# A change to a kernel

A Trainium2 kernel in raw Bass. Each change is traced through the code before it is run; then its result is given, and at the end why.

## The inputs

From the reference program:

~~~python
kernel_name = 'mk_rec_standalone_d1_rec_r8_79e6eb'
_drawn_inputs = setup_inputs
def setup_inputs(seed: int=0):
    np.random.seed(seed)
    _w = jnp.asarray
    def _rec_inputs():
        import jax
        import jax.numpy as jnp
        _rk = jax.random.key(seed)
        r_x = jax.random.randint(jax.random.fold_in(_rk, 1), (1024, 32), 0, 1000, jnp.int32)
        return r_x
    r_x = _rec_inputs()
    def _L0_rec_setup():
        import jax, jax.numpy as jnp
        import numpy as np
        F = 32
        V = 1000
        D = 64
        B = 1024
        P = F * (F - 1) // 2
        IN = F * D + P
        H1, H2, OUT = (1024, 512, 1000)
        key = jax.random.key(seed)
        ks = jax.random.split(key, 8)
        x = jax.random.randint(ks[0], (B, F), 0, V)
        emb_tables = jax.random.normal(ks[1], (F, V, D), dtype=jnp.float32) * 0.05
        W1 = jax.random.normal(ks[2], (IN, H1), dtype=jnp.float32) * (1.0 / np.sqrt(IN))
        b1 = jnp.zeros((H1,), dtype=jnp.float32)
        W2 = jax.random.normal(ks[3], (H1, H2), dtype=jnp.float32) * (1.0 / np.sqrt(H1))
        b2 = jnp.zeros((H2,), dtype=jnp.float32)
        W3 = jax.random.normal(ks[4], (H2, OUT), dtype=jnp.float32) * (1.0 / np.sqrt(H2))
        b3 = jnp.zeros((OUT,), dtype=jnp.float32)
        return {'x': x, 'emb_tables': emb_tables, 'W1': W1, 'b1': b1, 'W2': W2, 'b2': b2, 'W3': W3, 'b3': b3}
    _L0_rec_all = _L0_rec_setup()
    _L0_rec_in = {k: v for k, v in _L0_rec_all.items() if k in ('emb_tables', 'W1', 'b1', 'W2', 'b2', 'W3', 'b3')}
    del _L0_rec_all
    return {'r_x': r_x, 'L0_rec_emb_tables': _L0_rec_in['emb_tables'], 'L0_rec_W1': _L0_rec_in['W1'], 'L0_rec_b1': _L0_rec_in['b1'], 'L0_rec_W2': _L0_rec_in['W2'], 'L0_rec_b2': _L0_rec_in['b2'], 'L0_rec_W3': _L0_rec_in['W3'], 'L0_rec_b3': _L0_rec_in['b3']}
def setup_inputs(seed=0):
    import zlib
    import numpy as np
    out = dict(_drawn_inputs(seed))
    spreads = {'L0_rec_b1': (0.0, 0.384), 'L0_rec_b2': (0.0, 0.312), 'L0_rec_b3': (0.0, 0.1)}
    factors = {'L0_rec_emb_tables': 5.513, 'L0_rec_W1': 5.502}
    for name, (base, spread) in spreads.items():
        noise = np.random.default_rng([zlib.crc32(name.encode()), seed]).standard_normal(out[name].shape)
        drawn = base * np.exp(spread * noise) if base else spread * noise
        out[name] = jnp.asarray(drawn.astype(out[name].dtype))
    for name, factor in factors.items():
        out[name] = (out[name] * factor).astype(out[name].dtype)
    return out
~~~

## The kernel

This version passes the check below. Lines that stand in the diff are not repeated here, as marked.

~~~python
import concourse.bass as bass
from concourse import mybir
from contextlib import ExitStack
P = 128
B, F, V, D = 1024, 32, 1000, 64
H1, H2, OUT = 1024, 512, 1000
NB = 256
# ... lines 8 to 14 stand in the diff
OT = 125
RAWS = 4
RING = 4
XRING = 16
# ... lines 19 to 82 stand in the diff
    def grams_before(*item):
        return sum(o[0] == "gram" for o in ITEMS[:ITEMS.index(item)])
    def outs_before(item):
        return sum(ITEMS.index(o) < ITEMS.index(item) for o in OUTS)
    gd = nc.dram_tensor("gram_scratch", [4 * F, F, QB], fp32, kind="Internal").ap()
    ctx = ExitStack()
    with ctx:
        def sb(name, shape, dt):
            return ctx.enter_context(nc.sbuf_tensor(name, shape, dt))
        def pb(name, shape, dt):
            return ctx.enter_context(nc.psum_tensor(name, shape, dt))
        def sem(name):
            return ctx.enter_context(nc.semaphore(name))
        xi = sb("xi", [P, BLOCKS * BT, F], i32)
# ... lines 97 to 107 stand in the diff
        dg = sb("dg", [P, F, QB], fp32)
# ... lines 109 to 115 stand in the diff
        h2hi = sb("h2hi", [P, H2 // P, NB], fp32r)
# ... lines 117 to 124 stand in the diff
        s_const = sem("s_const")
# ... lines 126 to 132 stand in the diff
        s_used = sem("s_used")
        s_t = sem("s_t")
        s_xlo = sem("s_xlo")
        s_zeven = sem("s_zeven")
        s_zodd = sem("s_zodd")
        s_gram = sem("s_gram")
        s_dga = sem("s_dga")
# ... lines 140 to 149 stand in the diff
        s_h2hi = sem("s_h2hi")
        s_h2lo = sem("s_h2lo")
        s_sig = sem("s_sig")
        s_out = [sem(f"s_out{j}") for j in range(2)]
# ... lines 154 to 159 stand in the diff
            if kind == "pair":
# ... lines 161 to 175 stand in the diff
        def dg_of(g, c):
            return dg[F * c:F * (c + 1), :, :].rearrange("p j (t q) -> p j t q", t=BT)[:, :, :, 8 * g:8 * g + 8]
        @block.sync
        def _(sp):
            def load(u):
                if u >= len(STEPS):
                    return
# ... lines 183 to 201 stand in the diff
                    sp.wait_ge(s_dga, GROUPS * (n + 1))
                    sp.wait_ge(s_dgv, GROUPS * (n + 1))
                    sp.dma_start(gd, dg[:]).then_inc(s_gdw, 16)
                if kind == "move":
                    sp.wait_ge(s_gdw, 16 * (n + 1))
# ... lines 207 to 213 stand in the diff
                        sp.dma_start(gc[F * kk:F * (kk + 1) - 1, :, :, :].rearrange("i c s q -> i c (s q)"),
                                     src).then_inc(s_gc, 16)
                if kind == "out":
                    j = k[0]
                    sp.wait_ge(s_sig, 4 * n + j + 1)
                    sp.dma_start(out.rearrange("(s p) b -> p s b", p=OT)[:, 2 * j:2 * j + 2, n * NB:(n + 1) * NB],
                                 res[:, j % 2, :].rearrange("p (s b) -> p s b", s=2)).then_inc(s_out[j % 2], 16)
            for j in range(2):
                sp.wait_ge(s_out[j], 32 * BLOCKS)
# ... lines 223 to 246 stand in the diff
                    return
                w = width(STEPS[u][0])
# ... lines 249 to 262 stand in the diff
                    for c in range(2):
                        last = nc.scalar.copy(dg_of(g, c), gram_diagonal(g, c))
                    last.then_inc(s_dga, 1)
            def pairs_hi(n):
                act.wait_ge(s_gc, 64 * (n + 1))
                if n > 0:
                    act.wait_ge(s_used, used_after("pair", n - 1, CROSS - 1))
                nc.scalar.copy(gchi[:].rearrange("p s (t c q) -> p (s t) c q", t=BT, c=4),
# ... lines 271 to 281 stand in the diff
                    act.wait_ge(s_h2lo, 2 * n)
                for i in range(2):
                    j = 2 * bank + i
                    nc.scalar.activation(h2f[:, j, :], l2p[:, bank, NB * i:NB * (i + 1)], ACT.Relu,
                                         bias=b2s[:, j:j + 1]).then_inc(s_h2f, 1)
            def outputs(n, j):
                act.wait_ge(s_used, used_after("l3", n, j))
                if 2 * n + j // 2 > 0:
                    act.wait_ge(s_out[j % 2], 16 * (2 * n + j // 2))
                for i in range(2):
                    last = nc.scalar.activation(res[:, j % 2, NB * i:NB * (i + 1)],
                                                l2p[0:OT, j % 2, NB * i:NB * (i + 1)], ACT.Sigmoid,
                                                bias=b3s[:, 2 * j + i:2 * j + i + 1])
                last.then_inc(s_sig, 1)
# ... lines 296 to 303 stand in the diff
                    if n > 0:
                        act.wait_ge(s_gdw, 16 * n)
                    gram_copies(n)
                if kind == "pairs":
                    pairs_hi(n)
                if kind == "h1":
                    h1_out(n)
                if kind == "h2":
                    h2_out(n, k[0])
                if kind == "out":
                    outputs(n, k[0])
        @block.vector
        def _(dve):
            dve.wait_ge(s_x, 16)
# ... lines 318 to 324 stand in the diff
                w = width(STEPS[u][0])
# ... lines 326 to 341 stand in the diff
                    dve.wait_ge(s_gram, GROUPS * n + g + 1)
                    for c in range(2, 4):
                        last = nc.vector.tensor_copy(dg_of(g, c), gram_diagonal(g, c))
                    last.then_inc(s_dgv, 1)
            def pairs_lo(n):
                dve.wait_ge(s_gchi, n + 1)
                nc.vector.tensor_tensor(gclo[:].rearrange("p s (t c q) -> p (s t) c q", t=BT, c=4),
                                        gc[:].rearrange("p c s (t q) -> p (s t) c q", t=BT),
                                        gchi[:].bitcast(fp32).rearrange("p s (t c q) -> p (s t) c q", t=BT, c=4),
                                        ALU.subtract).then_inc(s_gclo, 1)
            def split(full, hi, lo, j, full_at, hi_sem, hi_at, lo_sem):
                two = slice(2 * j, 2 * j + 2)
                dve.wait_ge(*full_at)
                nc.vector.tensor_copy(hi[:, two, :], full[:, two, :]).then_inc(hi_sem, 1)
                dve.wait_ge(hi_sem, hi_at)
                nc.vector.tensor_tensor(lo[:, two, :], full[:, two, :], hi[:, two, :].bitcast(fp32),
                                        ALU.subtract).then_inc(lo_sem, 1)
            def h1_split(n):
# ... lines 360 to 366 stand in the diff
                split(h2f, h2hi, h2lo, j, (s_h2f, 4 * n + 2 * j + 2), s_h2hi, 2 * n + j + 1, s_h2lo)
# ... lines 368 to 375 stand in the diff
                    if n > 0:
                        dve.wait_ge(s_gdw, 16 * n)
                    gram_copies(n)
                if kind == "pairs":
                    pairs_lo(n)
                if kind == "h1":
                    h1_split(n)
                if kind == "h2":
# ... lines 384 to 411 stand in the diff
                    if g >= 2:
                        pe.wait_ge(s_dga, GROUPS * n + g - 1)
                        pe.wait_ge(s_dgv, GROUPS * n + g - 1)
                    for q in range(8):
                        for h in range(2):
                            for t in range(BT):
                                zq = z[D * t:D * (t + 1), 8 * g + q, 2 * h:2 * h + 2, :].rearrange("d c f -> d (c f)")
                                last = nc.tensor.matmul(misc[D * h:D * (h + 1), 2 * (g % 2) + t, D * q:D * (q + 1)],
                                                        zq, zq, start=True, stop=True)
# ... lines 421 to 435 stand in the diff
            def layer2(n, k, slot):
                bank, half = k // 2, k % 2
                if k == 0:
                    if n > 0:
                        pe.wait_ge(s_sig, 4 * n)
                    pe.wait_ge(s_dga, GROUPS * grams_before("l2", n, k))
                    pe.wait_ge(s_dgv, GROUPS * grams_before("l2", n, k))
                for c in range(4):
                    if bank == 0 and c % 2 == 0:
                        pe.wait_ge(s_h1lo, 4 * n + 2 * half + c // 2 + 1)
                    for i in range(2):
                        last = three(l2p[:, bank, NB * i:NB * (i + 1)], slot,
                                     slice(2 * P * c + P * i, 2 * P * c + P * (i + 1)),
                                     h1hi[:, 4 * half + c, :], h1lo[:, 4 * half + c, :],
                                     (half, c, i) == (0, 0, 0), (half, c) == (1, 3))
                return last
            def layer3(n, k, slot):
                if k == 0:
                    pe.wait_ge(s_h2lo, 2 * n + 1)
                if k >= 2:
                    pe.wait_ge(s_sig, 4 * n + k - 1)
                    pe.wait_ge(s_dga, GROUPS * grams_before("l3", n, k))
                    pe.wait_ge(s_dgv, GROUPS * grams_before("l3", n, k))
                for c in range(H2 // P):
                    if (k, c) == (0, 2):
                        pe.wait_ge(s_h2lo, 2 * n + 2)
                    for i in range(2):
                        last = three(l2p[0:OT, k % 2, NB * i:NB * (i + 1)], slot,
                                     slice(2 * OT * c + OT * i, 2 * OT * c + OT * (i + 1)),
                                     h2hi[:, c, :], h2lo[:, c, :], (c, i) == (0, 0), c == 3)
                return last
            for kind, n, *k in ITEMS:
                if kind == "tr":
# ... lines 469 to 479 stand in the diff
                        last = layer3(n, k[0], u % RING)
                    last.then_inc(s_used, 1)
def pair_rows():
    import numpy as np
    rows = np.full((CROSS, P), -1)
    for t in range(CROSS):
        for kk in range(4):
            shift = CROSS * kk + t + 1
            for i in range(F - 1):
                at = (i, i + shift) if i + shift < F else (i + shift - F, i + 1)
                a, b = sorted(2 * (j % KT) + j // KT for j in at)
                rows[t, F * kk + i] = F * D + a * F - a * (a + 1) // 2 + b - a - 1
    return rows
def kernel(r_x, L0_rec_emb_tables, L0_rec_W1, L0_rec_b1, L0_rec_W2, L0_rec_b2, L0_rec_W3, L0_rec_b3):
    import numpy as np
    import concourse.bacc as bacc
    from concourse import mybir as mb
    from concourse.bass_utils import run_bass_kernel_spmd
    w1_in = np.asarray(L0_rec_W1)
# ... lines 499 to 512 stand in the diff
        "b3": np.asarray(L0_rec_b3).reshape(OUT // OT, OT).T,
        "ident": np.eye(P, dtype=np.float32),
    }
    nc = bacc.Bacc("TRN2", target_bir_lowering=False, num_devices=1)
    args = [nc.dram_tensor(k + "_dram", v.shape, mb.dt.from_np(v.dtype), kind="ExternalInput").ap()
            for k, v in arrays.items()]
    out = nc.dram_tensor("out_dram", (OUT, B), mb.dt.float32, kind="ExternalOutput").ap()
    recsys_kernel(nc, *args, out)
    r = run_bass_kernel_spmd(nc, [{k + "_dram": np.ascontiguousarray(v) for k, v in arrays.items()}], core_ids=[0])
    return np.ascontiguousarray(np.asarray(r.results[0]["out_dram"]).T)
~~~

## The check

Each version is built for the chip and then run in the instruction-level simulator with its race detector on. The run must end, and the outputs must be finite and agree with the reference within bounds. A version can fail by a data race, a semaphore race, a deadlock, NaN or inf, wrong values, a read of memory that it has not written, or a refusal by the build. The simulator fills memory that was never written with NaN and refuses most reads of bytes that still belong to an earlier tile. The race detector takes semaphore waits and drains, with what follows from them, as order. Queue order serves between TensorE's matmuls and transposes, except in the row-tile case below; on another engine it does not order a compute instruction's write after an earlier compute instruction's read, whatever the distance. It also counts as data races, when nothing orders them, two engines on one PSUM bank and 32-partition quadrant, reads included; two matmuls from different row tiles of one tiling mode into one bank and quadrant; and two Pool instructions in which different Q7 cores both read or both write the same 16 partitions, the cores being counted from each operand's start partition. A wait on an engine's compute instruction covers its earlier compute instructions. Most reads of SBUF or PSUM bytes last written under another tensor's name are refused, padding included.

## Change 1, to the kernel above

~~~diff
--- before.py
+++ after.py
@@ -8,7 +8,13 @@
 BLOCKS = B // NB
 BT = NB // P
 KT = F * D // P
-KP = KT // 2
+GP = 6
+GT = 2 * GP
+LOOKS = KT - GT
+SLOTS = GP + LOOKS
+VP, VC = 125, 8
+HOTS = 3
+LEAD = 24
 QB = NB // 4
 GROUPS = QB // 16
 CROSS = 4
@@ -19,64 +25,77 @@
 AHEAD = 3
 LOADS_AHEAD = 6
 def schedule():
-    def emb(n, first, last):
-        for k in range(first, last):
+    def emb(n, *tiles):
+        for k in tiles:
             yield ("emb", n, k)
     def l2(n, k):
-        yield ("l2", n, k)
-        if k % 2 == 1:
-            yield ("h2", n, k // 2)
+        if n >= 0:
+            yield ("l2", n, k)
+            if k % 2 == 1:
+                yield ("h2", n, k // 2)
     def l3(n, k):
-        yield ("l3", n, k)
-        yield ("out", n, k)
-    def steps_with_previous(n):
+        if n >= 0:
+            yield ("l3", n, k)
+            yield ("out", n, k)
+    yield ("look", 0, 12)
+    for n in range(BLOCKS):
+        yield ("tr", n, 0)
+        yield from emb(n, 12, 0)
+        yield ("look", n, 13)
+        yield from emb(n, 1)
+        yield from l2(n - 1, 0)
         yield ("tr", n, 1)
-        yield from emb(n, 0, 2)
-        yield from l2(n - 1, 0)
-        for m in range(2, KP):
-            yield ("tr", n, m)
-            yield from (l2(n - 1, m - 1) if m <= 4 else l3(n - 1, m - 5) if m < 7 else emb(n, 11, 12))
-            yield from emb(n, 2 * m - 2, 2 * m if m < KP - 2 else 2 * m - 1) if m < 7 else ()
-    yield ("tr", 0, 0)
-    for n in range(BLOCKS):
-        if n == 0:
-            for m in range(1, KP - 2):
-                yield from emb(n, 2 * m - 2, 2 * m)
-                yield ("tr", n, m)
-            yield ("tr", n, 6)
-            yield from emb(n, 10, 11)
-            yield ("tr", n, 7)
-            yield from emb(n, 11, 12)
-        else:
-            yield from steps_with_previous(n)
+        yield from emb(n, 13)
+        yield from l2(n - 1, 1)
+        yield ("tr", n, 2)
+        yield from emb(n, 2)
+        yield from l2(n - 1, 2)
+        yield ("look", n, 14)
+        yield from emb(n, 3)
+        yield from l2(n - 1, 3)
+        yield ("tr", n, 3)
+        yield from emb(n, 14)
+        yield from l3(n - 1, 0)
+        yield ("look", n, 15)
+        yield from emb(n, 4)
+        yield from l3(n - 1, 1)
+        yield ("tr", n, 4)
+        yield from emb(n, 5)
+        yield from l3(n - 1, 2)
+        yield ("tr", n, 5)
+        yield from emb(n, 15, 6)
         yield ("gram", n)
-        yield from emb(n, 12, 14)
+        yield from emb(n, 7, 8)
         yield ("move", n)
-        if n > 0:
-            yield from l3(n - 1, 2)
-        yield from emb(n, 14, 15)
+        yield from emb(n, 9)
+        yield from l3(n - 1, 3)
+        yield from emb(n, 10)
         yield ("pairs", n)
-        yield from emb(n, 15, 16)
-        yield ("pair", n, 0)
-        yield ("pair", n, 1)
-        yield ("pair", n, 2)
-        yield ("pair", n, 3)
+        yield from emb(n, 11)
+        for k in range(CROSS):
+            yield ("pair", n, k)
         yield ("h1", n)
-        if n > 0:
-            yield from l3(n - 1, 3)
         if n + 1 < BLOCKS:
-            yield ("tr", n + 1, 0)
+            yield ("look", n + 1, 12)
     for k in range(4):
         yield from l2(BLOCKS - 1, k)
     for k in range(4):
         yield from l3(BLOCKS - 1, k)
-def recsys_kernel(nc, x, tables, w1, b1, w2, b2, w3, b3, ident_in, out):
+def gathers_before(h):
+    n, at = divmod(h, 2 * LOOKS)
+    if n == 0:
+        return (0, 0, 4, 8, 18, 24, 28, 32)[at]
+    return min(BLOCKS * 4 * GT, 4 * GT * n + LEAD - 10 + 6 * at)
+def recsys_kernel(nc, x, xt, tables, w1, w2, b2, w3, b3, ident_in, out):
     fp32, fp32r, i32 = mybir.dt.float32, mybir.dt.float32r, mybir.dt.int32
     ALU = mybir.AluOpType
     ACT = mybir.ActivationFunctionType
     ITEMS = list(schedule())
-    STEPS = [item for item in ITEMS if item[0] in ("emb", "pair", "l2", "l3")]
+    STEPS = [item for item in ITEMS if item[0] in ("emb", "pair", "l2", "l3", "look")]
     STEP = {item: u for u, item in enumerate(STEPS)}
+    SLOT = {item: i for i, item in enumerate(item for item in ITEMS if item[0] in ("tr", "look"))}
+    LOOK = {item: i for i, item in enumerate(item for item in ITEMS if item[0] == "look")}
+    LOOKED = list(LOOK)
     OUTS = [item for item in ITEMS if item[0] == "out"]
     def used_after(*item):
         return STEP[item] + 1
@@ -97,11 +116,14 @@
         offs = sb("offs", [P, BLOCKS * BT, F], i32)
         idx = sb("idx", [P, BLOCKS * BT, F], i32)
         ident = sb("ident", [P, P], fp32)
-        b1s = sb("b1s", [P, H1 // P], fp32)
         b2s = sb("b2s", [P, H2 // P], fp32)
         b3s = sb("b3s", [OT, OUT // OT], fp32)
         warm = sb("warm", [OT, 1], fp32)
-        emb = sb("emb", [P, 2, KT, BT, 2 * D], fp32)
+        vali = sb("vali", [P, VC], i32)
+        vals = sb("vals", [P, VC], fp32)
+        xb = sb("xb", [P, 2, 2, NB], i32)
+        hot = sb("hot", [P, HOTS, VC, NB], fp32r)
+        emb = sb("emb", [P, 2, GT, BT, 2 * D], fp32)
         xhi = sb("xhi", [P, XRING, NB], fp32r)
         xlo = sb("xlo", [P, XRING, NB], fp32r)
         z = sb("z", [P, P // 4, 4, F], fp32)
@@ -109,7 +131,6 @@
         gc = sb("gc", [P, 4, CROSS, QB], fp32)
         gchi = sb("gchi", [P, CROSS, NB], fp32r)
         gclo = sb("gclo", [P, CROSS, NB], fp32r)
-        h1f = sb("h1f", [P, H1 // P, NB], fp32)
         h1hi = sb("h1hi", [P, H1 // P, NB], fp32r)
         h1lo = sb("h1lo", [P, H1 // P, NB], fp32r)
         h2f = sb("h2f", [P, H2 // P, NB], fp32)
@@ -117,8 +138,7 @@
         h2lo = sb("h2lo", [P, H2 // P, NB], fp32r)
         res = sb("res", [OT, 2, 2 * NB], fp32)
         wraw = sb("wraw", [P, RAWS, H1], fp32)
-        whi = sb("whi", [P, RING, H1], fp32r)
-        wlo = sb("wlo", [P, RING, H1], fp32r)
+        wsplit = sb("wsplit", [P, RING, 2 * H1], fp32r)
         h1p = pb("h1p", [P, 4, 512], fp32)
         misc = pb("misc", [P, 4, 512], fp32)
         l2p = misc[:, 2:4, :]
@@ -126,7 +146,11 @@
         s_x = sem("s_x")
         s_offs = sem("s_offs")
         s_idx = sem("s_idx")
-        s_emb = [[sem(f"s_emb{i}_{m}") for m in range(KP)] for i in range(2)]
+        s_vali = sem("s_vali")
+        s_vals = sem("s_vals")
+        s_xb = [sem(f"s_xb{i}") for i in range(2)]
+        s_hot = sem("s_hot")
+        s_emb = [[sem(f"s_emb{i}_{m}") for m in range(GP)] for i in range(2)]
         s_raw = [sem(f"s_raw{r}") for r in range(RAWS)]
         s_whi = sem("s_whi")
         s_wlo = sem("s_wlo")
@@ -140,10 +164,9 @@
         s_dgv = sem("s_dgv")
         s_gdw = sem("s_gdw")
         s_gc = sem("s_gc")
-        s_gczero = sem("s_gczero")
+        s_gcones = sem("s_gcones")
         s_gchi = sem("s_gchi")
         s_gclo = sem("s_gclo")
-        s_h1f = sem("s_h1f")
         s_h1hi = sem("s_h1hi")
         s_h1lo = sem("s_h1lo")
         s_h2f = sem("s_h2f")
@@ -154,6 +177,14 @@
         block = ctx.enter_context(nc.Block())
         def width(kind):
             return OUT if kind == "l3" else H1
+        def whi(slot, w=H1):
+            return wsplit[:, slot, 0:w]
+        def wlo(slot, w=H1):
+            return wsplit[:, slot, H1:H1 + w]
+        def table_part(slot, half):
+            return wsplit[0:VP, slot, :].rearrange("p (g h d) -> p g h d", h=2, d=D)[:, :, half, :]
+        def table_raw(u):
+            return wraw[0:VP, u % RAWS, :].rearrange("p (g d) -> p g d", d=D)
         def chunk_in_dram(kind, n, k):
             if kind == "emb":
                 return w1[k]
@@ -161,15 +192,19 @@
                 return w1[KT + k]
             return w2[k] if kind == "l2" else w3[k]
         def two_tiles(m):
-            return slice(2 * m % XRING, 2 * m % XRING + 2)
-        def transposed(m):
-            return misc[:, m % 2, :].rearrange("p (k b) -> p k b", k=2)
-        def by_quad(m, odd, t):
-            half = transposed(m)[D * odd:D * (odd + 1), :, P * t:P * (t + 1)]
+            return slice(2 * m, 2 * m + 2)
+        def bank_of(*item):
+            return misc[:, SLOT[item] % 2, :].rearrange("p (k b) -> p k b", k=2)
+        def by_quad(n, m, odd, t):
+            half = bank_of("tr", n, m)[D * odd:D * (odd + 1), :, P * t:P * (t + 1)]
             return half.rearrange("d k (c q) -> d c q k", c=4)
         def z_of(m, odd, t):
             at = KT * odd + 2 * m
             return z[D * t:D * (t + 1), :, :, at:at + 2].rearrange("d q c k -> d c q k")
+        def quads(half, t):
+            return half[:, P * t:P * (t + 1)].rearrange("d (c q) -> d c q", c=4)
+        def z_of_tile(k, odd, t):
+            return z[D * t:D * (t + 1), :, :, KT * odd + k].rearrange("d q c -> d c q")
         def gram_diagonal(g, c):
             banks = misc[F * c:F * (c + 1), 2 * (g % 2):2 * (g % 2) + 2, :]
             return banks.rearrange("p t (q j) -> p j t q", q=8)[:, F * (c % 2):F * (c % 2 + 1), :, :]
@@ -183,19 +218,36 @@
                 kind, n, k = STEPS[u]
                 if u >= RAWS:
                     sp.wait_ge(s_wlo, u - RAWS + 1)
-                sp.dma_start(wraw[:, u % RAWS, 0:width(kind)],
-                             chunk_in_dram(kind, n, k)).then_inc(s_raw[u % RAWS], 16)
+                if kind == "look":
+                    src = bass.AP(tensor=tables.tensor, offset=2 * k * V * D,
+                                  ap=[[VC * D, VP], [V * D, 2], [1, VC * D]])
+                    sp.dma_start(wraw[0:VP, u % RAWS, :].rearrange("p (f e) -> p f e", f=2),
+                                 src).then_inc(s_raw[u % RAWS], 16)
+                else:
+                    sp.dma_start(wraw[:, u % RAWS, 0:width(kind)],
+                                 chunk_in_dram(kind, n, k)).then_inc(s_raw[u % RAWS], 16)
+            def load_x(i):
+                if i >= len(LOOKED):
+                    return
+                _, n, k = LOOKED[i]
+                if i >= 2:
+                    sp.wait_ge(s_hot, 2 * (i - 1))
+                src = bass.AP(tensor=xt.tensor, offset=2 * k * B + n * NB, ap=[[0, VP], [B, 2], [1, NB]])
+                sp.dma_start(xb[0:VP, i % 2, :, :], src).then_inc(s_xb[i % 2], 16)
             sp.dma_start(xi[:], x).then_inc(s_x, 16)
+            load_x(0)
             load(0)
+            load_x(1)
             sp.dma_start(ident[:], ident_in).then_inc(s_const, 16)
-            sp.dma_start(b1s[:], b1).then_inc(s_const, 16)
             sp.dma_start(b2s[:], b2).then_inc(s_const, 16)
             sp.dma_start(b3s[:], b3).then_inc(s_const, 16)
             for u in range(1, LOADS_AHEAD):
                 load(u)
             for kind, n, *k in ITEMS:
-                if kind in ("emb", "pair", "l2", "l3"):
+                if (kind, n, *k) in STEP:
                     load(STEP[kind, n, k[0]] + LOADS_AHEAD)
+                if kind == "look":
+                    load_x(LOOK[kind, n, k[0]] + 2)
                 if kind == "gram":
                     if n > 0:
                         sp.wait_ge(s_gc, 64 * n)
@@ -207,7 +259,7 @@
                     if n > 0:
                         sp.wait_ge(s_gclo, n)
                     else:
-                        sp.wait_ge(s_gczero, 1)
+                        sp.wait_ge(s_gcones, 1)
                     for kk in range(4):
                         src = bass.AP(tensor=gd.tensor, offset=(CROSS * kk + 1) * QB,
                                       ap=[[(F + 1) * QB, F - 1], [F * F * QB, 4], [1, CROSS * QB]])
@@ -223,24 +275,41 @@
         @block.gpsimd
         def _(pool):
             nc.gpsimd.iota(offs[:], [[0, BLOCKS * BT], [V, F]], base=0, channel_multiplier=0).then_inc(s_offs, 1)
-            pool.wait_ge(s_idx, 1)
-            for n in range(BLOCKS):
-                if n == 1:
+            nc.gpsimd.iota(vali[:], [[1, VC]], base=0, channel_multiplier=VC).then_inc(s_vali, 1)
+            pool.wait_ge(s_vali, 1)
+            nc.gpsimd.tensor_copy(vals[:], vali[:]).then_inc(s_vals, 1)
+            pool.wait_ge(s_vals, 1)
+            def ones(h):
+                i, f = divmod(h, 2)
+                pool.wait_ge(s_xb[i % 2], 16 * (i // 2 + 1))
+                if h >= HOTS:
+                    pool.wait_ge(s_used, used_after(*LOOKED[(h - HOTS) // 2]))
+                for c in range(VC):
+                    last = nc.gpsimd.tensor_scalar(hot[0:VP, h % HOTS, c, :], xb[0:VP, i % 2, f, :],
+                                                   vals[0:VP, c:c + 1], None, ALU.is_equal)
+                last.then_inc(s_hot, 1)
+            made = 0
+            gathers = [(n, k, t, f) for n in range(BLOCKS) for k in range(GT) for t in range(BT) for f in range(2)]
+            for g, (n, k, t, f) in enumerate(gathers):
+                while made < 2 * len(LOOKED) and gathers_before(made) <= g:
+                    ones(made)
+                    made += 1
+                m = k // 2
+                if g == 0:
+                    pool.wait_ge(s_idx, 1)
+                if (n, k, t, f) == (1, 0, 0, 0):
                     pool.wait_ge(s_idx, 2)
-                for m in range(KP):
-                    if n >= 2:
-                        pool.wait_ge(s_t, KP * (n - 2) + m + 1)
-                    for k in (2 * m, 2 * m + 1):
-                        for t in range(BT):
-                            for f in range(2):
-                                nc.gpsimd.indirect_dma_start(
-                                    emb[:, n % 2, k, t, f * D:(f + 1) * D], None, tables,
-                                    bass.IndirectOffsetOnAxis(
-                                        ap=idx[:, BT * n + t, 2 * k + f:2 * k + f + 1], axis=0),
-                                ).then_inc(s_emb[n % 2][m], 16)
+                if n >= 2 and (k % 2, t, f) == (0, 0, 0):
+                    pool.wait_ge(s_t, GP * (n - 2) + m + 1)
+                nc.gpsimd.indirect_dma_start(
+                    emb[:, n % 2, k, t, f * D:(f + 1) * D], None, tables,
+                    bass.IndirectOffsetOnAxis(ap=idx[:, BT * n + t, 2 * k + f:2 * k + f + 1], axis=0),
+                ).then_inc(s_emb[n % 2][m], 16)
+            for h in range(made, 2 * len(LOOKED)):
+                ones(h)
         @block.scalar
         def _(act):
-            act.wait_ge(s_const, 64)
+            act.wait_ge(s_const, 48)
             nc.scalar.activation(warm[:], b3s[:, 0:1], ACT.Sigmoid)
             def weight_hi(u):
                 if u >= len(STEPS):
@@ -249,14 +318,22 @@
                 act.wait_ge(s_raw[u % RAWS], 16 * (u // RAWS + 1))
                 if u >= RING:
                     act.wait_ge(s_used, u - RING + 1)
-                nc.scalar.copy(whi[:, u % RING, 0:w], wraw[:, u % RAWS, 0:w]).then_inc(s_whi, 1)
+                if STEPS[u][0] == "look":
+                    nc.scalar.copy(table_part(u % RING, 0), table_raw(u)).then_inc(s_whi, 1)
+                else:
+                    nc.scalar.copy(whi(u % RING, w), wraw[:, u % RAWS, 0:w]).then_inc(s_whi, 1)
             def transposed_hi(n, m):
-                i = KP * n + m
-                act.wait_ge(s_t, i + 1)
-                nc.scalar.copy(xhi[:, two_tiles(m), :], transposed(m))
+                act.wait_ge(s_t, GP * n + m + 1)
+                nc.scalar.copy(xhi[:, two_tiles(m), :], bank_of("tr", n, m))
                 for t in range(BT):
-                    last = nc.scalar.copy(z_of(m, 0, t), by_quad(m, 0, t))
+                    last = nc.scalar.copy(z_of(m, 0, t), by_quad(n, m, 0, t))
                 last.then_inc(s_zeven, 1)
+            def looked_up_hi(n, k):
+                act.wait_ge(s_used, used_after("look", n, k))
+                read = bank_of("look", n, k)
+                for f in range(2):
+                    nc.scalar.copy(xhi[D * f:D * (f + 1), k, :], read[0:D, f, :])
+                nc.scalar.copy(xlo[0:D, k, :], read[D:P, 0, :]).then_inc(s_zeven, 1)
             def gram_copies(n):
                 for g in range(GROUPS):
                     act.wait_ge(s_gram, GROUPS * n + g + 1)
@@ -271,11 +348,9 @@
                                gc[:].rearrange("p c s (t q) -> p (s t) c q", t=BT)).then_inc(s_gchi, 1)
             def h1_out(n):
                 act.wait_ge(s_used, used_after("pair", n, CROSS - 1))
-                if n > 0:
-                    act.wait_ge(s_h1lo, 4 * n)
-                for j in range(H1 // P):
-                    nc.scalar.activation(h1f[:, j, :], h1p[:, j // 2, NB * (j % 2):NB * (j % 2 + 1)], ACT.Relu,
-                                         bias=b1s[:, j:j + 1]).then_inc(s_h1f, 1)
+                for j in range(4):
+                    nc.scalar.activation(h1hi[:, 2 * j:2 * j + 2, :], h1p[:, j, :].rearrange("p (i b) -> p i b", i=2),
+                                         ACT.Relu).then_inc(s_h1hi, 1)
             def h2_out(n, bank):
                 act.wait_ge(s_used, used_after("l2", n, 2 * bank + 1))
                 if n > 0:
@@ -296,8 +371,10 @@
             for u in range(AHEAD):
                 weight_hi(u)
             for kind, n, *k in ITEMS:
-                if kind in ("emb", "pair", "l2", "l3"):
+                if (kind, n, *k) in STEP:
                     weight_hi(STEP[kind, n, k[0]] + AHEAD)
+                if kind == "look":
+                    looked_up_hi(n, k[0])
                 if kind == "tr":
                     transposed_hi(n, k[0])
                 if kind == "gram":
@@ -318,7 +395,7 @@
             dve.wait_ge(s_offs, 1)
             nc.vector.tensor_tensor(idx[:, 0:BT, :], xi[:, 0:BT, :], offs[:, 0:BT, :], ALU.add).then_inc(s_idx, 1)
             nc.vector.tensor_tensor(idx[:, BT:, :], xi[:, BT:, :], offs[:, BT:, :], ALU.add).then_inc(s_idx, 1)
-            nc.vector.memset(gc[:], 0.0).then_inc(s_gczero, 1)
+            nc.vector.memset(gc[:], 1.0).then_inc(s_gcones, 1)
             def weight_lo(u):
                 if u >= len(STEPS):
                     return
@@ -326,16 +403,32 @@
                 dve.wait_ge(s_whi, u + 1)
                 for i in range(4):
                     part = slice(w // 4 * i, w // 4 * (i + 1))
-                    last = nc.vector.tensor_tensor(wlo[:, u % RING, part], wraw[:, u % RAWS, part],
-                                                   whi[:, u % RING, part].bitcast(fp32), ALU.subtract)
+                    if STEPS[u][0] == "look":
+                        part = slice(VC // 2 * i, VC // 2 * (i + 1))
+                        last = nc.vector.tensor_tensor(table_part(u % RING, 1)[:, part, :], table_raw(u)[:, part, :],
+                                                       table_part(u % RING, 0)[:, part, :].bitcast(fp32), ALU.subtract)
+                    else:
+                        last = nc.vector.tensor_tensor(wlo(u % RING)[:, part], wraw[:, u % RAWS, part],
+                                                       whi(u % RING)[:, part].bitcast(fp32), ALU.subtract)
                 last.then_inc(s_wlo, 1)
             def transposed_lo(n, m):
-                i = KP * n + m
-                dve.wait_ge(s_zeven, i + 1)
-                nc.vector.tensor_tensor(xlo[:, two_tiles(m), :], transposed(m),
+                dve.wait_ge(s_zeven, SLOT["tr", n, m] + 1)
+                nc.vector.tensor_tensor(xlo[:, two_tiles(m), :], bank_of("tr", n, m),
                                         xhi[:, two_tiles(m), :].bitcast(fp32), ALU.subtract).then_inc(s_xlo, 1)
                 for t in range(BT):
-                    last = nc.vector.tensor_copy(z_of(m, 1, t), by_quad(m, 1, t))
+                    last = nc.vector.tensor_copy(z_of(m, 1, t), by_quad(n, m, 1, t))
+                last.then_inc(s_zodd, 1)
+            def looked_up_lo(n, k):
+                i = SLOT["look", n, k]
+                read = bank_of("look", n, k)
+                dve.wait_ge(s_used, used_after("look", n, k))
+                nc.vector.tensor_copy(xlo[D:P, k, :], read[D:P, 1, :]).then_inc(s_xlo, 1)
+                dve.wait_ge(s_zeven, i + 1)
+                for t in range(BT):
+                    nc.vector.tensor_tensor(z_of_tile(k, 0, t), quads(read[0:D, 0, :], t),
+                                            quads(xlo[0:D, k, :].bitcast(fp32), t), ALU.add)
+                    last = nc.vector.tensor_tensor(z_of_tile(k, 1, t), quads(read[D:P, 1, :], t),
+                                                   quads(xhi[D:P, k, :].bitcast(fp32), t), ALU.add)
                 last.then_inc(s_zodd, 1)
             def gram_copies(n):
                 for g in range(GROUPS):
@@ -360,7 +453,11 @@
                 if n > 0:
                     dve.wait_ge(s_used, used_after("l2", n - 1, 3))
                 for j in range(4):
-                    split(h1f, h1hi, h1lo, j, (s_h1f, 8 * n + 2 * j + 2), s_h1hi, 4 * n + j + 1, s_h1lo)
+                    dve.wait_ge(s_h1hi, 4 * n + j + 1)
+                    two = slice(2 * j, 2 * j + 2)
+                    nc.vector.scalar_tensor_tensor(h1lo[:, two, :], h1p[:, j, :].rearrange("p (i b) -> p i b", i=2), 0.0,
+                                                   h1hi[:, two, :].bitcast(fp32), ALU.max,
+                                                   ALU.subtract).then_inc(s_h1lo, 1)
             def h2_split(n, j):
                 if n > 0:
                     dve.wait_ge(s_used, used_after("l3", n - 1, 3))
@@ -368,8 +465,10 @@
             for u in range(AHEAD):
                 weight_lo(u)
             for kind, n, *k in ITEMS:
-                if kind in ("emb", "pair", "l2", "l3"):
+                if (kind, n, *k) in STEP:
                     weight_lo(STEP[kind, n, k[0]] + AHEAD)
+                if kind == "look":
+                    looked_up_lo(n, k[0])
                 if kind == "tr":
                     transposed_lo(n, k[0])
                 if kind == "gram":
@@ -384,28 +483,41 @@
                     h2_split(n, k[0])
         @block.tensor
         def _(pe):
-            pe.wait_ge(s_const, 64)
+            pe.wait_ge(s_const, 48)
             def three(dst, slot, cols, hi, lo, start, stop):
-                nc.tensor.matmul(dst, whi[:, slot, cols], hi, start=start, stop=False, skip_group_check=True)
-                nc.tensor.matmul(dst, whi[:, slot, cols], lo, start=False, stop=False, skip_group_check=True)
-                return nc.tensor.matmul(dst, wlo[:, slot, cols], hi, start=False, stop=stop,
+                nc.tensor.matmul(dst, whi(slot)[:, cols], hi, start=start, stop=False, skip_group_check=True)
+                nc.tensor.matmul(dst, whi(slot)[:, cols], lo, start=False, stop=False, skip_group_check=True)
+                return nc.tensor.matmul(dst, wlo(slot)[:, cols], hi, start=False, stop=stop,
                                         skip_group_check=True)
-            def transposes(n, m):
-                i = KP * n + m
-                pe.wait_ge(s_emb[n % 2][m], 128 * (n // 2 + 1))
+            def slot_free(i, n):
                 if i >= 2:
                     pe.wait_ge(s_zodd, i - 1)
-                if n > 0 and m < 2:
+                if n > 0 and i < SLOTS * n + 2:
                     pe.wait_ge(s_dga, GROUPS * n)
                     pe.wait_ge(s_dgv, GROUPS * n)
+            def transposes(n, m):
+                i = SLOT["tr", n, m]
+                pe.wait_ge(s_emb[n % 2][m], 128 * (n // 2 + 1))
+                slot_free(i, n)
                 for k in range(2):
                     for t in range(BT):
-                        last = nc.tensor.transpose(misc[:, m % 2, NB * k + P * t:NB * k + P * (t + 1)],
+                        last = nc.tensor.transpose(misc[:, i % 2, NB * k + P * t:NB * k + P * (t + 1)],
                                                    emb[:, n % 2, 2 * m + k, t, :], ident[:])
                 last.then_inc(s_t, 1)
+            def look_up(n, k, slot):
+                i, a = SLOT["look", n, k], LOOK["look", n, k]
+                slot_free(i, n)
+                for f in range(2):
+                    pe.wait_ge(s_hot, 2 * a + f + 1)
+                    for c in range(VC):
+                        last = nc.tensor.matmul(misc[:, i % 2, NB * f:NB * (f + 1)],
+                                                wsplit[0:VP, slot, P * (VC * f + c):P * (VC * f + c + 1)],
+                                                hot[0:VP, (2 * a + f) % HOTS, c, :], start=(f, c) == (0, 0),
+                                                stop=c == VC - 1, skip_group_check=True)
+                return last
             def gram(n):
-                pe.wait_ge(s_zeven, KP * (n + 1))
-                pe.wait_ge(s_zodd, KP * (n + 1))
+                pe.wait_ge(s_zeven, SLOTS * (n + 1))
+                pe.wait_ge(s_zodd, SLOTS * (n + 1))
                 if n > 0:
                     pe.wait_ge(s_sig, outs_before(("gram", n)))
                 for g in range(GROUPS):
@@ -421,15 +533,19 @@
                     last.then_inc(s_gram, 1)
             def layer1(kind, n, k, slot):
                 if kind == "emb":
-                    pe.wait_ge(s_xlo, KP * n + k // 2 + 1)
-                    hi, lo = xhi[:, k % XRING, :], xlo[:, k % XRING, :]
+                    if k < GT:
+                        pe.wait_ge(s_xlo, SLOT["tr", n, k // 2] + 1)
+                    else:
+                        pe.wait_ge(s_xlo, SLOT["look", n, k] + 1)
+                        pe.wait_ge(s_zeven, SLOT["look", n, k] + 1)
+                    hi, lo = xhi[:, k, :], xlo[:, k, :]
                 else:
                     pe.wait_ge(s_gclo, n + 1)
                     hi, lo = gchi[:, k, :], gclo[:, k, :]
-                first, final = (kind, k) == ("emb", 0), (kind, k) == ("pair", CROSS - 1)
+                first, final = (kind, k) == ("emb", GT), (kind, k) == ("pair", CROSS - 1)
                 for j in range(H1 // P):
                     if first and n > 0 and j % 2 == 0:
-                        pe.wait_ge(s_h1f, 8 * (n - 1) + j + 2)
+                        pe.wait_ge(s_h1lo, 4 * (n - 1) + j // 2 + 1)
                     last = three(h1p[:, j // 2, NB * (j % 2):NB * (j % 2 + 1)], slot,
                                  slice(P * j, P * (j + 1)), hi, lo, first and j % 2 == 0, final)
                 return last
@@ -469,11 +585,13 @@
                     transposes(n, k[0])
                 if kind == "gram":
                     gram(n)
-                if kind in ("emb", "pair", "l2", "l3"):
+                if (kind, n, *k) in STEP:
                     u = STEP[kind, n, k[0]]
                     pe.wait_ge(s_wlo, u + 1)
                     if kind in ("emb", "pair"):
                         last = layer1(kind, n, k[0], u % RING)
+                    elif kind == "look":
+                        last = look_up(n, k[0], u % RING)
                     elif kind == "l2":
                         last = layer2(n, k[0], u % RING)
                     else:
@@ -499,14 +617,15 @@
     rows = pair_rows()
     w_pair = np.zeros((CROSS * P, H1), w1_in.dtype)
     w_pair[rows.ravel() >= 0] = w1_in[rows[rows >= 0]]
+    w_pair[F - 1] = np.asarray(L0_rec_b1)
     w1 = np.concatenate([w1_in[:F * D], w_pair]).reshape(KT + CROSS, P, H1)
     w2 = np.asarray(L0_rec_W2).reshape(2, 4, P, 2, 2 * P).transpose(3, 0, 2, 1, 4).reshape(4, P, 8 * P)
     w3 = np.asarray(L0_rec_W3).reshape(4, P, 4, 2 * OT).transpose(2, 1, 0, 3).reshape(4, P, 8 * OT)
     arrays = {
         "x": np.asarray(r_x).reshape(BLOCKS * BT, P, F).transpose(1, 0, 2),
+        "xt": np.asarray(r_x).T,
         "tables": np.asarray(L0_rec_emb_tables).reshape(F * V, D),
         "w1": w1,
-        "b1": np.asarray(L0_rec_b1).reshape(H1 // P, P).T,
         "w2": w2,
         "b2": np.asarray(L0_rec_b2).reshape(H2 // P, P).T,
         "w3": w3,
~~~

### Trace

1. The diff in order.
- Constants: GP=6, GT=12, LOOKS=4, SLOTS=10, VP=125, VC=8, HOTS=3, LEAD=24. `schedule` is rewritten with "look" items, and `gathers_before` is new.
- `recsys_kernel` takes `xt` and loses `b1`. STEPS includes "look"; SLOT and LOOK are new.
- SBUF: `b1s` and `h1f` go, `vali`, `vals`, `xb`, `hot` arrive, `emb` shrinks, and `whi`/`wlo` merge into `wsplit`.
- Semaphores: `s_vali`, `s_vals`, `s_xb`, `s_hot`, `s_gcones` are added; `s_h1f` and `s_gczero` go.
- Sync: table loads, `load_x`, and s_const down to 48.
- Pool: one-hot builds are interleaved with the gathers.
- ACT and DVE: `looked_up_hi`/`looked_up_lo`, split table weights, h1hi straight from PSUM.
- PE: `slot_free`, `look_up`, new layer 1 waits.
- Host: b1 goes into `w_pair[F - 1]`, and `xt` is added.

2. Space, bytes per partition. xi, offs, idx 3072; ident, b2s, b3s, warm 564; vali and vals 64; xb 4096; hot 24576; emb 24576; xhi, xlo and z 49152; dg 8192; gc, gchi, gclo 12288; h1hi and h1lo 16384; h2f, h2hi, h2lo 12288; res 4096; wraw 16384; wsplit 32768. The sum is 208500. The Trainium skill's SBUF page gives about 208 KiB usable. About 4,300 bytes remain, more than the padding of the few small tensors takes.

3. Are the constants and arguments consistent? s_const receives three increments of 16 (ident, b2s, b3s), and both waits are 48. The arrays run x, xt, tables, w1, w2, b2, w3, b3, ident, which matches the signature. `xt` is (32, 1024), and the largest offset read is 30·1024+768+1024+255 = 32767, the last element.

4. Is the table layout right? The source gives partition p rows 8p to 8p+7 of two features, 512 elements each; 125·8 = 1000. `vali[p,c]` = 8p+c agrees. `table_part` places group g=8f+c with hi at columns 128g..+64 and lo in the next 64. The lhsT slice `P * (VC * f + c)` takes exactly that pair, so PSUM rows 0-63 hold hi and rows 64-127 hold lo. `start` is true only on (f,c)=(0,0); it clears the whole bank's bits, and f=1 first writes columns with clear bits, which overwrites. These values hold.

5. Can Pool deadlock? Block 0 builds one-hots before gathers 0, 0, 4, 8, 18, 24, 28, 32. h=3 waits for look 0, which needs h=0,1 only. h=5 at gather 24 waits for look(0,13), which follows tr(0,0) (8 gathers). h=7 at 32 waits for look(0,14), after tr(0,2) (24 gathers). Middle: h=15 at gather 62+42=104 waits for look(1,14), after tr(1,2), 72 gathers. h=23 at 152 waits for look(2,14), after tr(2,2), 120 gathers. Gather 144 waits for tr(1,0), whose looks have h up to 9. Last: h=30 and 31 come after all 192 gathers, which wait only for tr(1,m). No cycle.

6. Are `hot` and `xb` reused safely? h writes slot h%3, last read by look (h-3)//2, and waits for exactly that look's s_used. `load_x(i)` waits for s_hot 2(i-1), the count after both builds of i-2. `vals` is ordered after `vali` by s_vali, and `pool.wait_ge(s_vals, 1)` precedes its reads.

7. The h1 path. ACT now writes h1hi after the s_used of pair(n,3), which follows l2(n-1,3) on PE and, through the s_h1lo waits at emb(n,12), DVE's earlier reads. `first` is ("emb", 12), and the schedule issues `emb(n, 12, 0)` first. DVE reads bank j only after s_h1hi reaches 4n+j+1, while ACT has moved to bank j+1. `scalar_tensor_tensor` has one PSUM tensor and one SBUF tensor, both starting at partition 0. Closed.

8. The bias. Row 31 of `w_pair` is t=0, kk=0, i=31. The move DMAs write rows 32kk to 32kk+30, so row 31 keeps the memset's 1.0. `s_gcones` orders the memset before the first move. Closed.

9. The read of a looked-up bank. PE fills `misc[:, i % 2, :]`, one 2 KiB bank, all 128 partitions. ACT:
`act.wait_ge(s_used, used_after("look", n, k))`, two copies from `read[0:D, f, :]`, then `nc.scalar.copy(xlo[0:D, k, :], read[D:P, 0, :]).then_inc(s_zeven, 1)`.
DVE:
`dve.wait_ge(s_used, used_after("look", n, k))`, then `nc.vector.tensor_copy(xlo[D:P, k, :], read[D:P, 1, :]).then_inc(s_xlo, 1)`, and only afterwards `dve.wait_ge(s_zeven, i + 1)`.
Do the two engines meet? For look(0,12), i=0: ACT reads bank 0, partitions 64-127, columns 0-255. DVE reads bank 0, partitions 64-127, columns 256-511. The columns differ, but bank and quadrants 2 and 3 are shared. The Trainium skill's PSUM page says that a different address in the same bank and quadrant still collides, reads against reads included.

10. Does anything else order that pair? Before this DVE copy, DVE has waited for s_whi through `weight_lo(STEP + AHEAD)`; that increment comes from `weight_hi`, which ACT issues before `looked_up_hi`, so it does not cover ACT's third copy. In the other direction, ACT waits only for s_raw and s_used there. For look(0,12), u=0: s_used=1 releases both engines, and ACT's waits in `weight_hi(3)` concern s_raw only, since 3 < RING. Neither read is ordered with the other. The same holds for all 16 looks.

11. The rest of the look path. DVE's later adds read `read[0:D, 0, :]` and `read[D:P, 1, :]` after s_zeven i+1, so they follow all ACT copies. In `transposed_lo` the s_zeven wait stands before the first PSUM read, unlike the look path. `slot_free` waits for s_zodd i-1, covering slot i-2's DVE reads and, through s_zeven, ACT's. `layer1` waits for both s_xlo and s_zeven for k ≥ 12, so both halves of xlo are written.

12. Weighing. Space, Pool progress, values and reuse orders close. The one fault is certain in structure: from the first look on, ACT's copy of `read[D:P, 0, :]` and DVE's copy of `read[D:P, 1, :]` are unordered on one bank and on quadrants 2 and 3. The check counts that as a data race, so the forecast is a PSUM bank conflict reported at the first look.

Verdict before the run: it fails with a data race (chance of passing: 4 in 100).

### Result

The version failed with a data race.

~~~text
PsumBankConflict: PSUM bank conflict (core 0): Activation READ(misc) and the earlier DVE READ(misc) both use PSUM bank 4, partitions 64-95, and nothing orders them: the earlier instruction is DVE instruction #20 and engine Activation is only synchronized with DVE instructions through #7.
Prior Instruction I-2071 : DVE TensorCopy wait:S[s_used]>=1 out=[dt.float32r@xlo_set+265216:[[4096, 64], [1, 256]]] in=[dt.float32@misc_set+131328:[[2048, 64], [1, 256]]]  update:S[s_xlo]++1
Current Instruction I-1340 : ACT TensorCopy out=[dt.float32r@xlo_set+3072:[[4096, 64], [1, 256]]] in=[dt.float32@misc_set+131072:[[2048, 64], [1, 256]]]  update:S[s_zeven]++1
~~~

## Trying a fix

Steps 9 and 10 found this: I-1340 is ACT's copy of `read[D:P, 0, :]`, I-2071 DVE's copy of `read[D:P, 1, :]`, both on bank 4, partitions 64-95. A repair can order the two; moving DVE's existing `s_zeven` wait ahead of its copy does so for every look.

~~~diff
--- before.py
+++ after.py
@@ -423,6 +423,6 @@
                 read = bank_of("look", n, k)
                 dve.wait_ge(s_used, used_after("look", n, k))
+                dve.wait_ge(s_zeven, i + 1)
                 nc.vector.tensor_copy(xlo[D:P, k, :], read[D:P, 1, :]).then_inc(s_xlo, 1)
-                dve.wait_ge(s_zeven, i + 1)
                 for t in range(BT):
                     nc.vector.tensor_tensor(z_of_tile(k, 0, t), quads(read[0:D, 0, :], t),
~~~

`s_zeven` reaches i + 1 on the last of ACT's three copies, so every DVE read of the bank now follows every ACT read. The counts stay as they were. ACT's look path waits for PE's `s_used` and for nothing later on DVE, so no cycle arises. The remaining risk is a second fault, hidden so far because the run stopped at the first look; the reuse of `hot`, `xb` and `z` recounts cleanly, so passing is likely. Chance of passing: 86 in 100.

The patched version passed the check.

The run confirms that the order suffices for the check; the patched version was not run on a chip. It cures the fault, because `looked_up_lo` now waits for `s_zeven` before its first read of the bank. What it gives up is the overlap of DVE's copy with ACT's first two copies, which read other quadrants. A wait on `s_xlo` before ACT's third copy would be another place. In `looked_up_lo`, the `s_used` wait above the moved wait is now redundant, because ACT raises `s_zeven` only after its own `s_used` wait.

## Why change 1 failed

The rule that decides the case is on the Trainium skill's PSUM page: two engines on one PSUM bank and 32-partition quadrant need an order, reads against reads included, even on disjoint columns. Before the change ACT and DVE read the same quadrants in the transposed banks, and `transposed_lo` waited for `s_zeven` before its first read; the gram copies split their banks between the engines by quadrant.

On a chip the result could be wrong if the two reads overlap in time: the skill page measured overlapping streams of ScalarE and VectorE reads on one bank and quadrant as `PSUM_COLLISION` on 20 of 20 executes, mostly with wrong data. This kernel was not run on one.

The trace in hindsight. Steps 9 and 10 decided it.

Step 5 is false where it says of the 192 gathers that they "wait only for tr(1,m)". The wait is `s_t` at `GP * (n - 2) + m + 1`, so block 2's gathers wait for tr(0,m) and block 3's for tr(1,m); `s_idx` is waited for too. It still finds no cycle, because those items come earlier.

The space sum of 208500 bytes and the gather counts 104, 152 and 192 recount correctly. The patched version keeps the space, Pool order, bias row and h1 path unchanged, which settles those doubts for the check.

To carry over. When a change makes two engines access one PSUM bank, list every read and write by bank and quadrant, not by column. Check that semaphore waits or drains order each pair of accesses by different engines to one bank and quadrant, the first pair as well as the later ones; the bank rule asks for no order between different quadrants.
